# A change to a kernel

A Trainium2 kernel in raw Bass. Each change is traced through the code before it is run; then its result is given, and at the end why.

## The inputs

From the reference program:

~~~python
kernel_name = 'mk_macaron_d1_jaxref_r8_90a7e0'
_drawn_inputs = setup_inputs
def setup_inputs(seed: int=0):
    np.random.seed(seed)
    _w = jnp.asarray
    def _L0_attn_setup():
        import jax, jax.numpy as jnp
        import numpy as np
        N_HEAD = 16
        EPS = 1e-05
        ROPE_BASE = 10000.0
        key = jax.random.key(seed)
        ks = jax.random.split(key, 6)
        B, T, C = (2, 256, 128)
        s = 0.02
        return {'x': jax.random.normal(ks[0], (B, T, C), dtype=jnp.float32), 'wq': jax.random.normal(ks[1], (C, C), dtype=jnp.float32) * s, 'wk': jax.random.normal(ks[2], (C, C), dtype=jnp.float32) * s, 'wv': jax.random.normal(ks[3], (C, C), dtype=jnp.float32) * s, 'wproj': jax.random.normal(ks[4], (C, C), dtype=jnp.float32) * s, 'g_rms': jnp.ones((C // N_HEAD,), dtype=jnp.float32)}
    _L0_attn_in = _L0_attn_setup()
    def _L0_ffn_setup():
        import jax, jax.numpy as jnp
        import numpy as np
        D_MODEL, D_FF, N_EXP = (128, 512, 8)
        key = jax.random.key(seed)
        ks = jax.random.split(key, 8)
        s = lambda fan_in: 1.0 / np.sqrt(fan_in)
        x = jax.random.normal(ks[0], (4, 256, D_MODEL), dtype=jnp.float32)
        Wr = jax.random.uniform(ks[1], (N_EXP, D_MODEL), jnp.float32, -s(D_MODEL), s(D_MODEL))
        br = jax.random.uniform(ks[2], (N_EXP,), jnp.float32, -s(D_MODEL), s(D_MODEL))
        W1 = jax.random.uniform(ks[3], (N_EXP, D_FF, D_MODEL), jnp.float32, -s(D_MODEL), s(D_MODEL))
        b1 = jax.random.uniform(ks[4], (N_EXP, D_FF), jnp.float32, -s(D_MODEL), s(D_MODEL))
        W2 = jax.random.uniform(ks[5], (N_EXP, D_MODEL, D_FF), jnp.float32, -s(D_FF), s(D_FF))
        b2 = jax.random.uniform(ks[6], (N_EXP, D_MODEL), jnp.float32, -s(D_FF), s(D_FF))
        return {'x': x, 'Wr': Wr, 'br': br, 'W1': W1, 'b1': b1, 'W2': W2, 'b2': b2}
    _L0_ffn_in = _L0_ffn_setup()
    _d = {'L0_attn_x': _L0_attn_in['x'], 'L0_attn_wq': _L0_attn_in['wq'], 'L0_attn_wk': _L0_attn_in['wk'], 'L0_attn_wv': _L0_attn_in['wv'], 'L0_attn_wproj': _L0_attn_in['wproj'], 'L0_attn_g_rms': _L0_attn_in['g_rms'], 'L0_ffn_Wr': _L0_ffn_in['Wr'], 'L0_ffn_br': _L0_ffn_in['br'], 'L0_ffn_W1': _L0_ffn_in['W1'], 'L0_ffn_b1': _L0_ffn_in['b1'], 'L0_ffn_W2': _L0_ffn_in['W2'], 'L0_ffn_b2': _L0_ffn_in['b2']}
    _x0 = _d['L0_attn_x']
    _d['L0_attn_x'] = jax.random.normal(jax.random.fold_in(jax.random.key(seed), 1), (16, 256, 128), dtype=_x0.dtype)
    del _x0
    return _d
def setup_inputs(seed=0):
    import zlib
    import numpy as np
    out = dict(_drawn_inputs(seed))
    spreads = {'L0_attn_g_rms': (1.0, 0.6)}
    factors = {'L0_attn_wq': 6.196, 'L0_attn_wk': 8.0, 'L0_attn_wv': 5.443, 'L0_attn_wproj': 5.307}
    for name, (base, spread) in spreads.items():
        noise = np.random.default_rng([zlib.crc32(name.encode()), seed]).standard_normal(out[name].shape)
        drawn = base * np.exp(spread * noise) if base else spread * noise
        out[name] = jnp.asarray(drawn.astype(out[name].dtype))
    for name, factor in factors.items():
        out[name] = (out[name] * factor).astype(out[name].dtype)
    return out
~~~

## The kernel

This version passes the check below. Parts that the changes do not touch are left out, as marked.

~~~python
import concourse.bass as bass
from concourse import mybir
from contextlib import ExitStack
import numpy as np
P = 128
SEQ_TILES = 2
N_SEQ = 16
N_TILES = N_SEQ * SEQ_TILES
T = SEQ_TILES * P
N_HEAD = 16
HD = P // N_HEAD
N_EXP = 8
D_FF = 512
FC = D_FF // P
EPS = 1e-5
S_TILES = N_TILES + N_EXP - 1
N_PAIR = N_TILES // 2
CH = 4
N_CHUNK = N_TILES // CH
GH = 4
# ... lines 21 to 53 left out
CAP = N_TILES * P + P
R_X2 = 15
ROUTE_LOTS = ((0, 18), (18, 26), (26, 32))
# ... lines 57 to 67 left out
FULL = ROUTE_LOTS[1][1] - N_EXP + 1
# ... lines 69 to 73 left out
LAST = {"moments": 4, "variance": 5, "inverse": 6, "logits": 6, "hot": 7, "seen": 8, "rank": 10, "place": 9,
# ... lines 75 to 77 left out
def program(nc, x, wqkvT, wpT, g_rms, wrT, br, w1T, b1, w2T, b2,
            ident, before, ones, expert_rank, tile_start, rope_cos, rope_sin, out):
    F32, F32R, I32, BF16 = mybir.dt.float32, mybir.dt.float32r, mybir.dt.int32, mybir.dt.bfloat16
    ALU, ACT, AX = mybir.AluOpType, mybir.ActivationFunctionType, mybir.AxisListType.X
# ... lines 82 to 90 left out
    with ctx:
        def sb(name, shape, dt=F32):
            return ctx.enter_context(nc.sbuf_tensor(name, shape, dt))
# ... lines 94 to 109 left out
        Unit = sb("Unit", [P, P])
        Wr = sb("Wr", [P, N_EXP])
        Wr32 = sb("Wr32", [P, 32])
# ... lines 113 to 119 stand in the diff
        G8 = sb("G8", [P, HD])
        Cos = sb("Cos", [P, SEQ_TILES, HD])
        Sin = sb("Sin", [P, SEQ_TILES, HD])
# ... lines 123 to 126 left out
        Dm = sb("Dm", [P, N_TILES])
        Var = sb("Var", [P, N_TILES])
        LnVar = sb("LnVar", [P, N_TILES])
# ... lines 130 to 137 stand in the diff
        Pad = sb("Pad", [P, N_EXP])
        PadI = sb("PadI", [P, N_EXP], I32)
        End = sb("End", [P, N_EXP])
# ... lines 141 to 152 left out
        OffF = sb("OffF", [P, S_TILES])
        OffI = sb("OffI", [P, S_TILES], I32)
        Counts = sb("Counts", [P, N_EXP])
# ... lines 156 to 162 stand in the diff
        ModF = sb("ModF", [P, N_TILES], BF16)
        DivF = sb("DivF", [P, N_TILES], BF16)
        Col = sb("Col", [P, P, 2], BF16)
        Tile = sb("Tile", [P, S_TILES, 2], BF16)
        FromEnd = sb("FromEnd", [P, N_TILES], BF16)
        Row = sb("Row", [P, 1])
        AtCol = sb("AtCol", [P, N_PAIR, P, 2], BF16)
# ... lines 170 to 176 stand in the diff
        Xs2 = AtCol[:].rearrange("p b d i -> p (b d i)").bitcast(F32)[:, 0:R_X2 * ROW].rearrange("p (u r) -> p u r", r=ROW)
        Xr = sb("Xr", [P, 2, P])
# ... lines 179 to 198 left out
        Smax = sb("Smax", [P, 2, SEQ_TILES, P])
        NmaxT = sb("NmaxT", [P, 2, T], F32R)
# ... lines 201 to 208 stand in the diff
        route_in = sem("route_in")
        b1_in = sem("b1_in")
# ... lines 211 to 237 left out
        lot_out = [sem(f"lot_out{i}") for i in range(len(ROUTE_LOTS))]
# ... lines 239 to 245 left out
        totals_ready = sem("totals_ready")
        after_ready = sem("after_ready")
# ... lines 248 to 252 left out
        tok_ps = sem("tok_ps")
        tok_ready = sem("tok_ready")
# ... lines 255 to 292 left out
        exp_ready = sem("exp_ready")
        rden_ready = sem("rden_ready")
# ... lines 295 to 301 stand in the diff
        STATS_AT = {(-3, 1)[c - 2] if c < 4 else 8 * c - 26: c + 2 for c in range(2, N_CHUNK)}
        ROOT_AT = {(-2, 2)[c - 2] if c < 4 else 8 * c - 23: c + 2 for c in range(2, N_CHUNK)}
        POOL_LOTS = 6
        GATHER_AT = {}
        for j in range(GROUPS[1], N_TILES):
            GATHER_AT.setdefault(GATHER_STEP[j - GROUPS[1]], []).append(j)
# ... lines 308 to 314 stand in the diff
        def seq(n, lead):
            b, r = divmod(n + lead, N_GRP)
# ... lines 317 to 337 left out
        use7["rank", len(ROUTE_LOTS) - 1] = len(use7) + 1
        rank_sems = {i: (filled6, emptied6, use6["rank", i]) for i in RANK_AT.values()}
        rank_sems[len(ROUTE_LOTS) - 1] = filled7, emptied7, use7["rank", len(ROUTE_LOTS) - 1]
# ... lines 341 to 358 left out
        def count(first, n, u):
            return len([t for t in range(first, n + 1) if t % R_YS == u])
        @block.sync
        def _(sp):
            for dst, src in ((I, ident), (Wr, wrT)):
                sp.dma_start(dst[:], src).then_inc(turn_in, 16)
# ... lines 365 to 371 stand in the diff
            half = N_EXP * D_FF // 2
            sp.dma_start(W1[:, 0:half], w1T[:, 0:half]).then_inc(w1_in, 16)
            sp.wait_ge(const_done, N_CONST)
# ... lines 375 to 378 left out
            sp.dma_start(B2[:], b2.partition_broadcast(P)).then_inc(b2_in, 16)
            sp.dma_start(W1[:, half:], w1T[:, half:]).then_inc(w1_in, 16)
            for a in (0, half):
                sp.dma_start(W2[:, a:a + half], w2T[:, a:a + half]).then_inc(w2_in, 16)
            def late_loads():
                for dst, src in ((G8, g_rms.partition_broadcast(P)), (Cos, rope_cos), (Sin, rope_sin)):
                    sp.dma_start(dst[:], src).then_inc(rope_in, 16)
                sp.dma_start(Wqkv[:, 0:2 * P], wqkvT[:, 0:2 * P]).then_inc(rope_in, 16)
                sp.dma_start(Wqkv[:, 2 * P + N_EXP:3 * P + N_EXP], wqkvT[:, 2 * P:3 * P]).then_inc(rope_in, 16)
                for g in range(N_GRP):
                    for h in range(GH):
                        at = 2 * GH * HD * (g // 2) + 2 * HD * h + HD * (g % 2)
                        sp.dma_start(Wp[at:at + HD, 0:P], wpT[HD * (GH * g + h):HD * (GH * g + h + 1), :]).then_inc(wp_in, 16)
# ... lines 392 to 403 left out
            def fetch_tile(t):
# ... lines 405 to 407 left out
                first = sp.value_load(OffI[0:1, t:t + 1], min_val=0, max_val=N_EXP * CAP)
                sp.dma_start(Xs2[:, t % R_X2, :], slots[ds(first, P), :]).then_inc(x2_in[t % R_X2], 16)
            sp.wait_ge(offs_ready, 1)
            for i in range(2):
                sp.wait_ge(lot_out[i], 16 * (ROUTE_LOTS[i][1] - ROUTE_LOTS[i][0]))
# ... lines 413 to 415 left out
            for e in range(N_EXP):
                first = sp.value_load(SentI[0:1, e:e + 1], min_val=0, max_val=N_EXP * CAP - P)
                sp.dma_start(slots[ds(first, P), :], Sent[:]).then_inc(sent_out, 16)
            sp.wait_ge(offs_ready, 2)
            sp.wait_ge(sent_out, 16 * (N_EXP + 1))
            sp.wait_ge(lot_out[2], 16 * (ROUTE_LOTS[2][1] - ROUTE_LOTS[2][0]))
# ... lines 422 to 425 left out
        @block.gpsimd
        def _(pool):
# ... lines 428 to 434 stand in the diff
            nc.gpsimd.memset(HL[:, :, :, :, :, 3, :].rearrange("p u q t h d -> p (u q t h) d").bitcast(F32), 0.0).then_inc(const_done, 1)
            nc.gpsimd.memset(Vg[:], 0.0).then_inc(const_done, 1)
            nc.gpsimd.iota(Region[:], [[CAP, N_EXP]], channel_multiplier=0, allow_small_or_imprecise_dtypes=True).then_inc(const_done, 1)
            nc.gpsimd.iota(Id[:], [[P, N_TILES]], channel_multiplier=1).then_inc(const_done, 1)
            nc.gpsimd.memset(Sent[:], 0.0).then_inc(const_done, 1)
            pool.wait_ge(const_done, 12)
            nc.gpsimd.iota(Sent[:, P + 2:P + 3].bitcast(I32), [[0, 1]], base=N_TILES * P, channel_multiplier=0).then_inc(const_done, 1)
            nc.gpsimd.memset(Vg[:].rearrange("p u t k c -> p (u t k) c")[:, :, 0:GH * 32]
# ... lines 443 to 449 stand in the diff
                    pool.wait_ge(y_ready, t - R_XS + 1)
                pool.indirect_dma_start(
                    Xs[:, u, 0:P + 2], None, rows,
                    bass.IndirectOffsetOnAxis(ap=TokI[:, t:t + 1], axis=0),
# ... lines 454 to 457 left out
            def place(i, j):
                if j == ROUTE_LOTS[i][0]:
# ... lines 460 to 477 left out
            def lot_layernorm(i):
# ... lines 479 to 485 left out
                pt(Dm[:, r], St[:, r, 1], St[:, r, 4], ALU.subtract)
# ... lines 487 to 489 left out
                pt(Dm[:, r], Dm[:, r], Dm[:, r], ALU.mult).then_inc(lot_terms, 1)
                ps(Mean[:, r], Mean[:, r], 0.5, None, ALU.mult)
                ps(Var[:, r], Var[:, r], 1.0 / P, EPS, ALU.mult, ALU.add)
                pool.wait_ge(lot_terms, done + 2)
                ps(Dm[:, r], Dm[:, r], 0.25, None, ALU.mult).then_inc(lot_terms, 1)
                pool.wait_ge(lot_terms, done + 3)
                pt(Var[:, r], Var[:, r], Dm[:, r], ALU.add).then_inc(ln_var, 1)
            def rope(b, tt):
# ... lines 498 to 504 left out
                nc.gpsimd.tensor_tensor(Rot[:, u, :, tt, :].rearrange("p q (h d) -> p q h d", d=HD), heads,
                                        RopeA[:, tt].unsqueeze(2).to_broadcast([P, 2, N_HEAD, HD]), ALU.mult)
                half = HD // 2
                swapped = RotB[:, :, tt, :].rearrange("p q (h d) -> p q h d", d=HD)
                for a, c in ((0, half), (half, 0)):
                    last = nc.gpsimd.tensor_tensor(swapped[:, :, :, a:a + half], heads[:, :, :, c:c + half],
                                                   RopeB[:, tt, :, a:a + half].unsqueeze(2).to_broadcast([P, 2, N_HEAD, half]),
                                                   ALU.mult)
                last.then_inc(rot_terms, 1)
                if tt == 1:
                    j = SEQ_TILES * b
                    pool.wait_ge(std_ready, lot(j))
                    nc.gpsimd.tensor_tensor(Lg[:, j:j + SEQ_TILES, :], QkRaw[:, u, :, 2 * P:2 * P + N_EXP],
                                            Std[:, j:j + SEQ_TILES].unsqueeze(2).to_broadcast([P, SEQ_TILES, N_EXP]),
                                            ALU.mult).then_inc(logit_in, 1)
                pool.wait_ge(rot_terms, 2 * b + tt + 1)
                nc.gpsimd.tensor_tensor(Rot[:, u, :, tt, :], Rot[:, u, :, tt, :], RotB[:, :, tt, :], ALU.add).then_inc(rot_ready, 1)
            def split(b):
# ... lines 523 to 536 left out
                for qk, lo in LOW:
                    hl = HL[:, u, qk].rearrange("p t h s d -> p (t h) s d")
                    last = nc.gpsimd.tensor_tensor(hl[:, :, lo, :], Rn[:, u, n * qk:n * qk + n],
                                                   hl[:, :, 0, :].bitcast(F32), ALU.subtract)
                last.then_inc(hl_ready, 1)
            def lot_logits():
                r = slice(*ROUTE_LOTS[0])
                shape = [P, r.stop - r.start, N_EXP]
                pool.wait_ge(ln_rstd, N_LOT + 2)
                nc.gpsimd.tensor_tensor(NegMr[:, r], Mean[:, r], Rstd[:, r], ALU.mult).then_inc(lg_terms, 1)
                pool.wait_ge(emptied7, use7["proj", r.stop // SEQ_TILES - 1])
                nc.gpsimd.tensor_tensor(Lg[:, r], Lg[:, r], Rstd[:, r].unsqueeze(2).to_broadcast(shape), ALU.mult).then_inc(lg_terms, 1)
                pool.wait_ge(lg_terms, 2)
                nc.gpsimd.tensor_scalar(NegMr[:, r], NegMr[:, r], -1.0, None, ALU.mult).then_inc(ln_shift, 1)
                nc.gpsimd.tensor_tensor(Lg[:, r], Lg[:, r], Br[:].unsqueeze(1).to_broadcast(shape), ALU.add).then_inc(lg_ready, 1)
            def step(n):
# ... lines 553 to 562 left out
                if n == POOL_NORM_AT:
                    lot_layernorm(N_LOT + 1)
                if n == POOL_LOGITS_AT:
# ... lines 566 to 574 stand in the diff
                if t + R_XS < S_TILES:
                    gather(t + R_XS)
                for j in EARLY_LOADS.get(t, ()):
# ... lines 578 to 588 left out
            for i in range(2):
                for j in range(*ROUTE_LOTS[i]):
                    place(i, j)
            nc.gpsimd.drain()
            last = list(range(*ROUTE_LOTS[2]))
# ... lines 594 to 599 left out
        def _(pe):
            def turn_chunk(c):
# ... lines 602 to 604 left out
                for u in range(CH):
                    last = nc.tensor.transpose(PS[:, TURN_BANKS[c % len(TURN_BANKS)], u * P:(u + 1) * P], X[:, CH * c + u, :], I[:])
# ... lines 607 to 613 left out
            def turn_logits(r):
                pe.wait_ge(lgT_ready, r + 1)
                for u in range(CH):
                    last = nc.tensor.transpose(PS[:, LG_BANKS[r], u * P:(u + 1) * P], LgT[:, r, u * P:(u + 1) * P], I[:])
# ... lines 618 to 631 stand in the diff
                bank = rank_bank(i)
                pe.wait_ge(emptied, use - 1)
# ... lines 634 to 650 stand in the diff
                def x_transpose(t):
                    n = K0 + t
                    pe.wait_ge(xr_ready, n + 1)
# ... lines 654 to 657 left out
                    nc.tensor.transpose(PS[:, xt_bank(n), 0:P], Xr[:, n % 2, :], I[:]).then_inc(xsT_ps, 1)
# ... lines 659 to 686 left out
                for t in range(S_TILES + 1):
                    if k:
                        for n in DRAIN_FIRST.get(t, ()):
                            step(n)
                        if t == LAST["rank"]:
                            rank(len(ROUTE_LOTS) - 1)
# ... lines 693 to 712 left out
            def fill_const(count):
                for _ in range(count):
                    nc.tensor.matmul(PS[:, 7, :], Col[:, :, 0], Col[:].rearrange("p c i -> p (c i)").unsqueeze(1).to_broadcast([P, 2, 2 * P]),
                                     start=True, stop=True)
# ... lines 717 to 723 left out
            def qk_transpose(m):
                b, g = divmod(m, N_GRP)
                u = b % 2
                heads = slice(GH * g, GH * (g + 1))
# ... lines 728 to 732 left out
                for qk in range(2):
                    for tt in range(SEQ_TILES):
                        v = HL[:, u, qk, tt, heads].bitcast(F32).rearrange("p h s d -> p (h s d)")
                        last = nc.tensor.transpose(PS[:, 7, qk * T + tt * P:qk * T + (tt + 1) * P], v, I[:])
                last.then_inc(filled7, 1)
            def max_scores(m, pair):
# ... lines 739 to 749 left out
                for tt in range(SEQ_TILES):
                    for h in (2 * pair, 2 * pair + 1):
                        rows = slice(32 * h, 32 * h + SPLIT)
# ... lines 753 to 763 left out
            def scores(m):
# ... lines 765 to 769 left out
                for c in range(SEQ_TILES):
                    for h in range(GH):
                        rows = slice(32 * h, 32 * h + SPLIT + 1)
# ... lines 773 to 776 left out
            def values(m):
# ... lines 778 to 783 left out
                for c in range(SEQ_TILES):
                    for h in range(GH):
                        at = (GH * 32 + HD + 1) * g + 32 * h - (HD + 1) * (g % 2)
                        last = nc.tensor.matmul(PS[32 * h:32 * h + 32, 6, 0:T], weights[:, c, at:at + 32], Pt[:, m % 2, h, c, :],
# ... lines 788 to 790 left out
            def y_transpose(b):
                pe.wait_ge(emptied6, use6["yu", 2 * b + 1])
                for tt in range(SEQ_TILES):
                    for p in range(2):
                        at = (2 * tt + p) * P
                        last = nc.tensor.transpose(PS[:, 7, at:at + P], YuT[:, (2 * b + p) % N_GRP, tt * P:(tt + 1) * P], I[:])
                last.then_inc(filled7, 1)
            def turn(n):
# ... lines 799 to 801 left out
                if b >= 0:
                    pe.wait_ge(emptied7, use7["yb", b])
                    for tt in range(SEQ_TILES):
                        last = nc.tensor.transpose(PS[:, 7, tt * P:(tt + 1) * P], Yn[:, tt, :], I[:])
                if c >= 0:
                    pe.wait_ge(xn_seq, c + 1)
                    for tt in range(SEQ_TILES):
                        last = nc.tensor.transpose(PS[:, 7, T + tt * P:T + (tt + 1) * P], XN[:, SEQ_TILES * (c % 2) + tt, :], I[:])
                last.then_inc(filled7, 1)
            def project(b):
                pe.wait_ge(emptied7, use7["turn", N_GRP * b + 7])
                for tt in range(SEQ_TILES):
                    last = nc.tensor.matmul(PS[:, 7, tt * (P + N_EXP):(tt + 1) * (P + N_EXP)], YnT[:, tt * P:(tt + 1) * P], Wp[:],
                                            start=True, stop=True)
                last.then_inc(filled7, 1)
            def wp_turn():
                pe.wait_ge(wp_in, 16 * N_HEAD)
                pe.wait_ge(y_ready, SINGLE)
                nc.tensor.transpose(PS[:, 7, 0:P], Wp[:, 0:P], I[:]).then_inc(wpT_ps, 1)
# ... lines 821 to 857 left out
            pe.wait_ge(const_done, 1)
            fill_const(8)
            pe.wait_ge(turn_in, 16 * 2)
            pe.wait_ge(unit_ready, 1)
            nc.tensor.matmul(PS[:, 5, 0:N_EXP], Unit[:], Wr[:], start=True, stop=True).then_inc(wr_sum, 1)
            for c in range(6):
                turn_chunk(c)
                if c < 4:
                    fill_const(1)
            pe.wait_ge(wr_centred, 1)
            logits(0)
            turn_chunk(6)
# ... lines 870 to 882 stand in the diff
            experts(0)
            pe.wait_ge(y_ready, S_TILES)
# ... lines 885 to 888 left out
        def _(act):
            def copy(dst, src):
                return nc.scalar.activation(dst, src, ACT.Copy)
# ... lines 892 to 905 left out
            def ids():
                act.wait_ge(at_tile, 1)
                act.wait_ge(const_done, N_CONST)
                nc.scalar.activation(Ids[:, :, 1, :, :], AtTile[:], ACT.Copy, scale=Row[:, 0:1]).then_inc(ids_ready, 1)
            def experts(k):
# ... lines 911 to 938 left out
                def run():
                    x_evacuate(0)
                    for t in range(S_TILES):
                        if k:
                            for n in DRAIN_FIRST.get(t, ()):
                                step(n)
                            if t == LAST["inverse"]:
                                inverse_deviation(N_LOT + len(ROUTE_LOTS))
# ... lines 947 to 1071 left out
        def _(dve):
            def link(ins):
                links[0] += 1
                ins.then_inc(step_done, 1)
                dve.wait_ge(step_done, links[0])
            links = [0]
            tt_, ts_ = nc.vector.tensor_tensor, nc.vector.tensor_scalar
# ... lines 1079 to 1091 left out
            def variance(i):
# ... lines 1093 to 1097 left out
                ts_(Var[:, r], Var[:, r], 1.0 / P, EPS, ALU.mult, ALU.add).then_inc(ln_var, 1)
# ... lines 1099 to 1101 left out
            def row_shift(i):
                r = slice(*ROUTE_LOTS[i - 1]) if i else slice(0, N_TILES)
                dve.wait_ge(ln_rstd, N_LOT + 1 + i if i else 1)
                nc.vector.scalar_tensor_tensor(out=NegMr[:, r], in0=Mean[:, r], scalar=-1.0, in1=Rstd[:, r],
                                               op0=ALU.mult, op1=ALU.mult).then_inc(ln_shift, 1)
# ... lines 1107 to 1117 left out
            def pick(r):
# ... lines 1119 to 1122 left out
                link(tt_(Hot[:, r], ranks, over_experts(Mx[:, r]), ALU.is_equal))
            def seen(r):
                for e in range(N_EXP):
                    last = nc.vector.tensor_tensor_scan(Seen[:, r, e], OneCol[:, r], Hot[:, r, e], 0.0, ALU.mult, ALU.add)
                return last
            def slot_numbers(r, groups=()):
                shape = [P, r.stop - r.start, N_EXP]
                if groups:
                    a, b, c = groups
                    for k, (lo, hi) in enumerate(((0, a), (a, b), (b, c))):
                        last = tt_(Place[:, lo:hi], Seen[:, lo:hi], Bases[:, k].unsqueeze(1).to_broadcast([P, hi - lo, N_EXP]), ALU.add)
# ... lines 1134 to 1136 left out
                    link(tt_(Far, Place[:, b:c], Limit[:].unsqueeze(1).to_broadcast(far), ALU.is_ge))
                    tt_(Lg[:, a:c], Lg[:, a:c], Jump[:, 0].unsqueeze(1).to_broadcast(past), ALU.mult)
                    link(tt_(Far, Far, Jump[:, 1].unsqueeze(1).to_broadcast(far), ALU.mult))
                    link(tt_(Place[:, a:c], Place[:, a:c], Lg[:, a:c], ALU.add))
                    link(tt_(Place[:, b:c], Place[:, b:c], Far, ALU.add))
                else:
                    link(tt_(Place[:, r], Seen[:, r], Base[:].unsqueeze(1).to_broadcast(shape), ALU.add))
                link(tt_(Place[:, r], Place[:, r], Hot[:, r], ALU.mult))
                link(nc.vector.tensor_reduce(SlotF[:, r], Place[:, r], AX, ALU.add))
                return nc.vector.tensor_copy(SlotI[:, r], SlotF[:, r])
            def whole_tiles(counts, up):
                shift = P.bit_length() - 1
                link(ts_(PadI[:], counts, float(P - 1 if up else 0), None, ALU.add))
                link(ts_(PadI[:], PadI[:], shift, shift, ALU.logical_shift_right, ALU.logical_shift_left))
                link(nc.vector.tensor_copy(Pad[:], PadI[:]))
            def ends():
                link(nc.vector.tensor_tensor_scan(End[:], OneCol[:, 0:N_EXP], Pad[:], 0.0, ALU.mult, ALU.add))
            def tile_experts(a, b, into):
# ... lines 1155 to 1157 left out
                link(nc.vector.tensor_reduce(ExpF[:, a:b], ExpC[:, a:b], AX, ALU.add))
                return ts_(into[:, a:b], ExpF[:, a:b], float(N_EXP - 1), None, ALU.min)
            def tile_offsets(a, b):
                shape = [P, b - a, N_EXP]
                link(tt_(ExpC[:, a:b], ExpC[:, a:b], Gap[:].unsqueeze(1).to_broadcast(shape), ALU.mult))
                link(nc.vector.tensor_reduce(OffF[:, a:b], ExpC[:, a:b], AX, ALU.add))
                link(tt_(OffF[:, a:b], OffF[:, a:b], Start[:, 0:b - a], ALU.add))
            def lot_logits(i):
                r = slice(*ROUTE_LOTS[i])
# ... lines 1167 to 1169 left out
            def lot_seen(i):
                a, b = ROUTE_LOTS[i]
                link(seen(slice(a, b)))
                if i == 0:
                    run = nc.vector.tensor_copy(Run[:, 0, :], Seen[:, b - 1, :])
                else:
                    run = tt_(Run[:, i, :], Run[:, i - 1, :], Seen[:, b - 1, :], ALU.add)
                run.then_inc(totals_ready, 1)
            def lot_take(i):
# ... lines 1179 to 1181 left out
                if i == len(ROUTE_LOTS) - 1:
# ... lines 1183 to 1187 left out
            def lot_place(i):
                filled, emptied, use = rank_sems[i]
                dve.wait_ge(emptied, use)
                slot_numbers(slice(*ROUTE_LOTS[i])).then_inc(lot_ready, 1)
            def full_table():
                whole_tiles(Counts[:], False)
                ends()
                link(ts_(Gap[:], Pad[:], -1.0, float(CAP), ALU.mult, ALU.add))
# ... lines 1196 to 1199 left out
                link(ts_(End[:], End[:], float(FULL * P), None, ALU.min))
                nc.vector.tensor_copy(Done[:, 0:1], End[:, 0:1])
                link(tt_(Done[:, 1:N_EXP], End[:, 1:N_EXP], End[:, 0:N_EXP - 1], ALU.subtract))
            def rest_ends():
                whole_tiles(Counts[:], True)
                link(tt_(Pad[:], Pad[:], Done[:, 0:N_EXP], ALU.subtract))
                ends()
            def rest_gaps():
                link(tt_(Gap[:], Done[:, 1:N_EXP + 1], Done[:, 0:N_EXP], ALU.subtract))
                link(tt_(Gap[:], Gap[:], Pad[:], ALU.subtract))
                link(ts_(Gap[:], Gap[:], float(CAP), None, ALU.add))
            def rest_experts():
                tile_experts(FULL, S_TILES, Exp2I).then_inc(slots_ready, 1)
            def rest_offsets():
                dve.wait_ge(slots_ready, 3)
                tile_offsets(FULL, S_TILES)
                ts_(OffI[:, FULL:S_TILES], OffF[:, FULL:S_TILES], Done[:, 0:1], float(N_EXP * CAP), ALU.add, ALU.min)\
                    .then_inc(offs_ready, 1)
            def route():
                every = slice(0, N_TILES)
                for r in range(2):
                    half = slice(r * N_TILES // 2, (r + 1) * N_TILES // 2)
                    dve.wait_ge(logits_ps, r + 1)
                    last = tt_(Lg[:, half].rearrange("p (i u) e -> p u i e", u=CH),
# ... lines 1224 to 1235 stand in the diff
                link(ts_(PadsI[:], PadsI[:], shift, shift, ALU.logical_shift_right, ALU.logical_shift_left))
                link(nc.vector.tensor_copy(Ends[:], PadsI[:]))
                nc.vector.tensor_copy(Pads[:, 0], Ends[:, 0])
                link(tt_(Pads[:, 1:3], Ends[:, 1:3], Ends[:, 0:2], ALU.subtract))
                link(nc.vector.tensor_tensor_scan(Ends[:].rearrange("p k e -> p (k e)"), OneCol[:, 0:3 * N_EXP],
                                                  Pads[:].rearrange("p k e -> p (k e)"), 0.0, ALU.mult, ALU.add))
                nc.vector.scalar_tensor_tensor(out=Base[:], in0=Ends[:, 0], scalar=-1.0, in1=Pads[:, 0],
                                               op0=ALU.add, op1=ALU.subtract)
                tt_(Jump[:], Ends[:, 1:3], Pads[:, 1:3], ALU.subtract)
# ... lines 1245 to 1247 left out
                link(tt_(Jump[:], Jump[:], Ends[:, 0:2], ALU.subtract))
                link(slot_numbers(every, GROUPS))
                ts_(Mod[:], SlotI[:], P - 1, None, ALU.bitwise_and)
                link(ts_(Div[:], SlotI[:], P.bit_length() - 1, None, ALU.logical_shift_right))
                nc.vector.tensor_copy(ModF[:], Mod[:])
                dve.wait_ge(const_done, N_CONST)
                link(nc.vector.tensor_copy(DivF[:], Div[:]))
                def pairs(v):
                    return v.rearrange("p (b i) -> p b i", i=2).unsqueeze(2)
                wide = [P, N_PAIR, S_TILES, 2]
# ... lines 1258 to 1276 stand in the diff
                dve.wait_ge(b1_ready, 1)
                dve.wait_ge(b2_in, 16)
                ts_(B2[:], B2[:], 0.5, None, ALU.mult).then_inc(b2_ready, 1)
                dve.wait_ge(b2_ready, 1)
            def experts(k):
                K0 = k * S_TILES
                def scale(t):
# ... lines 1284 to 1288 left out
                    ts_(Xr[:, n % 2, :], xs[:, u, 0:P], xs[:, u, P:P + 1], xs[:, u, P + 1:P + 2],
                        ALU.mult, ALU.add).then_inc(xr_ready, 1)
# ... lines 1291 to 1299 left out
                def relu(t):
# ... lines 1301 to 1305 left out
                    for c in range(2, FC):
                        last = ts_(HsT[:, n % 2, c, :], PS[:, h_bank(n) + 1, (c - 2) * P:(c - 1) * P],
                                   Bs[:, n % 2, c:c + 1], 0.0, ALU.add, ALU.max)
                    last.then_inc(hB_ready, 1)
                def output(t):
# ... lines 1311 to 1319 left out
                    nc.vector.scalar_tensor_tensor(out=Ys[:, n % R_YS, :], in0=PS[:, y_bank(n), 0:P], scalar=0.5, in1=xs,
                                                   op0=ALU.mult, op1=ALU.add).then_inc(y_ready, 1)
# ... lines 1322 to 1357 left out
            def rope_tables():
                half = HD // 2
                dve.wait_ge(rope_in, 16 * 5)
                for qk in range(2):
                    scale = HD ** -0.5 if qk == 0 else 1.0
                    for a, c in ((0, half), (half, 0)):
                        wide = [P, SEQ_TILES, half]
                        g_same = G8[:, a:a + half].unsqueeze(1).to_broadcast(wide)
                        g_swap = G8[:, c:c + half].unsqueeze(1).to_broadcast(wide)
                        nc.vector.scalar_tensor_tensor(out=RopeA[:, :, qk, a:a + half], in0=Cos[:, :, a:a + half],
                                                       scalar=scale, in1=g_same, op0=ALU.mult, op1=ALU.mult)
                        last = nc.vector.scalar_tensor_tensor(out=RopeB[:, :, qk, a:a + half], in0=Sin[:, :, a:a + half],
                                                              scalar=scale, in1=g_swap, op0=ALU.mult, op1=ALU.mult)
# ... lines 1371 to 1380 left out
            def sums(b):
# ... lines 1382 to 1385 left out
                nc.vector.tensor_reduce(Ss[:, u], Sq[:, u].rearrange("p q t (h d) -> p (q t h) d", d=HD),
                                        AX, ALU.add).then_inc(ss_sum, 1)
                dve.wait_ge(ss_sum, b + 1)
                ts_(Ss[:, u], Ss[:, u], 1.0 / HD, EPS, ALU.mult, ALU.add).then_inc(ss_ready, 1)
            def normalise(b):
# ... lines 1391 to 1396 left out
                tt_(Rn[:, u], Rot[:, u].rearrange("p q t (h d) -> p (q t h) d", d=HD),
                    Rr[:, u].unsqueeze(2).to_broadcast([P, n, HD]), ALU.mult).then_inc(rn_ready, 1)
# ... lines 1399 to 1405 left out
            def maxima(m, pair):
# ... lines 1407 to 1410 left out
                at = 64 * pair + g
                nc.vector.tensor_reduce(Smax[:, b % 2, :, at:at + 33:32].rearrange("p t h -> p h t"),
                                        PS[:, max_bank(m, pair):max_bank(m, pair) + 2, :].rearrange("p h (t s) -> p h t s", s=T),
                                        AX, ALU.max).then_inc(smax_ready, 1)
            def y_normalise(b):
# ... lines 1416 to 1421 left out
                tt_(Yn[:].rearrange("p t (n j d) -> p (t n) j d", j=2, d=HD), yb[:, :, :, 0:HD],
                    Rden[:].unsqueeze(3).to_broadcast([P, SEQ_TILES * N_HEAD // 2, 2, HD]), ALU.mult)\
                    .then_inc(emptied7, 1)
            def residual(b):
# ... lines 1426 to 1433 left out
                stats(slice(SEQ_TILES * b, SEQ_TILES * b + SEQ_TILES), stats_done)
            def step(n):
# ... lines 1436 to 1464 left out
                if n in HOT_AT:
                    if HOT_AT[n] == 0:
                        dve.wait_ge(lg_ready, 1)
                    one_hot(slice(*ROUTE_LOTS[HOT_AT[n]]))
                if n in PICK_AT:
                    pick(slice(*ROUTE_LOTS[PICK_AT[n]]))
# ... lines 1471 to 1474 left out
            def last_lot(t):
                i = len(ROUTE_LOTS) - 1
                r = slice(*ROUTE_LOTS[i])
# ... lines 1478 to 1485 left out
                if t == LAST["seen"]:
# ... lines 1487 to 1502 left out
            dve.wait_ge(turn_in, 16 * 2)
            dve.wait_ge(wr_sum, 1)
            nc.vector.scalar_tensor_tensor(out=Wr32[:, 0:N_EXP], in0=PS[:, 5, 0:N_EXP], scalar=-1.0 / P, in1=Wr[:],
                                           op0=ALU.mult, op1=ALU.add).then_inc(wr_centred, 1)
# ... lines 1507 to 1515 stand in the diff
            route()
            experts(0)
# ... lines 1518 to 1521 left out
def kernel(**inputs):
# ... lines 1523 to 1534 left out
    arrays = {
# ... lines 1536 to 1540 left out
        "br": lay(a["br"]),
# ... lines 1542 to 1546 left out
        "before": (row[:, None] < row[None, :]).astype(np.float32),
        "ones": np.ones((P, P), np.float32),
# ... lines 1549 to 1559 left out
~~~

## The check

Each version is built for the chip and then run in the instruction-level simulator with its race detector on. The run must end, and the outputs must be finite and agree with the reference within bounds. A version can fail by a data race, a semaphore race, a deadlock, NaN or inf, wrong values, a read of memory that it has not written, or a refusal by the build. The simulator fills memory that was never written with NaN and refuses most reads of bytes that still belong to an earlier tile.

## Change 1, to the kernel above

~~~diff
--- before.py
+++ after.py
@@ -113,7 +113,10 @@
         Br = sb("Br", [P, N_EXP])
         I = sb("I", [P, P])
         Before = sb("Before", [P, P])
-        Ones = sb("Ones", [P, P])
+        Ahead = sb("Ahead", [P, P], BF16)
+        Ones = sb("Ones", [P, P], BF16)
+        Ranks32 = sb("Ranks32", [P, 2, S_TILES], BF16)
+        Fresh = sb("Fresh", [P, N_EXP, N_TILES], BF16)
         Rank = sb("Rank", [P, N_EXP])
         Start = sb("Start", [P, S_TILES])
         Region = sb("Region", [P, N_EXP])
@@ -130,8 +133,9 @@
         Std = sb("Std", [P, N_TILES])
         XnT = sb("XnT", [P, 2, T])
         Lg = sb("Lg", [P, N_TILES, N_EXP])
-        Hot = sb("Hot", [P, N_TILES, N_EXP])
-        Seen = sb("Seen", [P, N_TILES, N_EXP])
+        HotE = sb("HotE", [P, N_EXP, N_TILES])
+        SeenE = sb("SeenE", [P, N_EXP, N_TILES], BF16)
+        Hot, Seen = (e_major[:].rearrange("p e j -> p j e") for e_major in (HotE, SeenE))
         Mx = sb("Mx", [P, N_TILES])
         OneCol = sb("OneCol", [P, N_TILES])
         Base = sb("Base", [P, N_EXP])
@@ -156,7 +160,7 @@
         SentI = sb("SentI", [P, N_EXP], I32)
         Gap = sb("Gap", [P, N_EXP])
         Done = sb("Done", [P, N_EXP + 1])
-        Run = sb("Run", [P, len(ROUTE_LOTS), N_EXP])
+        Run = sb("Run", [P, len(ROUTE_LOTS), N_EXP], BF16)
         Place = sb("Place", [P, N_TILES, N_EXP])
         Mod = sb("Mod", [P, N_TILES], I32)
         Div = sb("Div", [P, N_TILES], I32)
@@ -170,7 +174,6 @@
         AtTile = sb("AtTile", [P, N_PAIR, S_TILES, 2], BF16)
         ExpC2 = AtTile[:].rearrange("p b t i -> p (b t i)")[:, 0:S_TILES * 3 * N_EXP].rearrange("p (t x) -> p t x", x=3 * N_EXP)
         Ids = sb("Ids", [P, N_PAIR, 2, S_TILES, 2], BF16)
-        TokLo = sb("TokLo", [P, S_TILES])
         TokF = sb("TokF", [P, S_TILES])
         TokI = sb("TokI", [P, S_TILES], I32)
         Xs = sb("Xs", [P, R_XS, ROW])
@@ -201,8 +204,9 @@
         YuT = sb("YuT", [P, N_GRP, T])
         Rden = sb("Rden", [P, SEQ_TILES * N_HEAD // 2, 2])
         Yn = sb("Yn", [P, SEQ_TILES, P])
-        Far, After = Yn[:, 0, :].rearrange("p (j e) -> p j e", e=N_EXP), Yn[:, 1, :]
+        Far, After = Yn[:, 0, :].rearrange("p (j e) -> p j e", e=N_EXP), Yn[:, 1, 0:P // 2].bitcast(BF16)
         YnT = sb("YnT", [P, T])
+        NotBefore = YnT[:, 0:P]
         PS = pb("PS", [P, 8, 512])
         x_in = [sem(f"x_in{c}") for c in range(N_CHUNK)]
         turn_in = sem("turn_in")
@@ -295,7 +299,7 @@
         const_done = sem("const_done")
         block = ctx.enter_context(nc.Block())
         N_ALL = N_SEQ * N_GRP
-        N_CONST = 16
+        N_CONST = 21
         END = N_ALL + 5
         LOT = [None, slice(0, 2), slice(2, CH)] + [slice(CH * c, CH * c + CH) for c in range(1, N_CHUNK)]
         LN = [slice(0, N_TILES)] + LOT[1:] + [slice(a, b) for a, b in ROUTE_LOTS]
@@ -308,7 +312,7 @@
         def lot(j):
             return 1 if j < 2 else 2 + j // CH if j >= CH else 2
         TURN_BANKS, LGT_BANKS, LG_BANKS = (0, 1, 4), (2, 3), (6, 5)
-        COL_TILES = N_TILES // 2
+        COL_TILES = N_TILES // 4
         HIGH, LOW = ((0, slice(0, 3, 2)), (1, slice(0, 2))), ((0, 1), (1, 2))
         def group(m):
             return 0 <= m < N_ALL
@@ -365,7 +369,7 @@
             for c in range(N_CHUNK):
                 a, b = c * CH, (c + 1) * CH
                 sp.dma_start(X[:, a:b, :], x_tiles[:, a:b, :]).then_inc(x_in[c], 16)
-            for dst, src in ((Ones, ones), (Br, br.partition_broadcast(P)), (Before, before),
+            for dst, src in ((Before, before), (Br, br.partition_broadcast(P)),
                              (Rank, expert_rank), (Start, tile_start.rearrange("a t -> (a t)").partition_broadcast(P))):
                 sp.dma_start(dst[:], src).then_inc(route_in, 16)
             sp.dma_start(B1rows[:], b1.rearrange("(r p) -> r p", p=P)).then_inc(b1_in, 16)
@@ -428,7 +432,7 @@
             nc.gpsimd.iota(Col[:], [[1, P], [0, 2]], channel_multiplier=0, allow_small_or_imprecise_dtypes=True).then_inc(const_done, 1)
             nc.gpsimd.iota(Tile[:], [[1, S_TILES], [0, 2]], channel_multiplier=0, allow_small_or_imprecise_dtypes=True).then_inc(const_done, 1)
             nc.gpsimd.memset(XX[:, :, ROW:ROW_STEP], 0.0).then_inc(const_done, 1)
-            nc.gpsimd.iota(FromEnd[:], [[-1, N_TILES]], base=N_TILES, channel_multiplier=0, allow_small_or_imprecise_dtypes=True).then_inc(const_done, 1)
+            nc.gpsimd.iota(FromEnd[:], [[P, N_TILES]], base=-N_TILES * P, channel_multiplier=0, allow_small_or_imprecise_dtypes=True).then_inc(const_done, 1)
             nc.gpsimd.iota(Row[:], [[0, 1]], channel_multiplier=1, allow_small_or_imprecise_dtypes=True).then_inc(const_done, 1)
             nc.gpsimd.memset(Xs[:], 0.0).then_inc(const_done, 1)
             nc.gpsimd.memset(Smax[:], 0.0).then_inc(const_done, 1)
@@ -443,7 +447,19 @@
                              .rearrange("p n (h r) -> p n h r", r=32)[:, :, :, HD:HD + 1], 1.0).then_inc(const_done, 1)
             nc.gpsimd.memset(Zero[:], 0.0).then_inc(const_done, 1)
             nc.gpsimd.memset(HL[:, :, 1, :, :, 3, 0:1].rearrange("p u t h d -> p u (t h) d").bitcast(F32), 1.0).then_inc(const_done, 1)
+            nc.gpsimd.memset(Ones[:], 1.0).then_inc(const_done, 1)
+            nc.gpsimd.memset(Ranks32[:, 0, :], float(N_TILES)).then_inc(const_done, 1)
+            nc.gpsimd.memset(Ranks32[:, 1, :], 0.0).then_inc(const_done, 1)
+            nc.gpsimd.memset(Fresh[:], 1.0).then_inc(const_done, 1)
+            pool.wait_ge(const_done, N_CONST - 1)
+            nc.gpsimd.memset(Fresh[:, :, 0:1], 0.0).then_inc(const_done, 1)
             pool.wait_ge(const_done, N_CONST)
+            pool.wait_ge(route_in, 16 * 4)
+            pool.wait_ge(turn_in, 16 * 2)
+            nc.gpsimd.tensor_scalar(NotBefore, Before[:], -1.0, 1.0, ALU.mult, ALU.add).then_inc(after_ready, 1)
+            nc.gpsimd.tensor_copy(Ahead[:], Before[:]).then_inc(after_ready, 1)
+            pool.wait_ge(after_ready, 1)
+            nc.gpsimd.tensor_tensor(After, NotBefore, I[:], ALU.subtract).then_inc(after_ready, 1)
             def gather(t):
                 u = t % R_XS
                 if t >= R_XS:
@@ -566,9 +582,9 @@
                     lot_logits()
                 if n == DRAIN_AT:
                     nc.gpsimd.drain()
-            pool.wait_ge(tok_ready, 1)
             for c in range(N_CHUNK):
                 pool.wait_ge(rows_out[c], 16)
+            pool.wait_ge(tok_ready, 1)
             for t in range(R_XS):
                 gather(t)
             for t in range(S_TILES):
@@ -618,14 +634,14 @@
                 last.then_inc(logits_ps, 1)
             def totals():
                 pe.wait_ge(totals_ready, 1)
-                pe.wait_ge(after_ready, 1)
+                pe.wait_ge(after_ready, 3)
                 first, second, every = (Seen[:, j - 1, :] for j in GROUPS)
                 nc.tensor.matmul(PS[:, 3, 0:2 * N_EXP], Ones[:], Seen[:, GROUPS[0] - 1:GROUPS[1]:GROUPS[1] - GROUPS[0], :], start=True, stop=True)
                 nc.tensor.matmul(PS[:, 3, 2 * N_EXP:3 * N_EXP], Ones[:], every, start=True, stop=True)
-                nc.tensor.matmul(PS[:, 3, 3 * N_EXP:4 * N_EXP], Before[:], first, start=True, stop=True)
+                nc.tensor.matmul(PS[:, 3, 3 * N_EXP:4 * N_EXP], Ahead[:], first, start=True, stop=True)
                 for at, ahead, own in ((4, first, second), (5, second, every)):
                     nc.tensor.matmul(PS[:, 3, at * N_EXP:(at + 1) * N_EXP], After, ahead, start=True, stop=False)
-                    last = nc.tensor.matmul(PS[:, 3, at * N_EXP:(at + 1) * N_EXP], Before[:], own, start=False, stop=True)
+                    last = nc.tensor.matmul(PS[:, 3, at * N_EXP:(at + 1) * N_EXP], Ahead[:], own, start=False, stop=True)
                 last.then_inc(counts_ps, 1)
             def rank(i):
                 filled, emptied, use = rank_sems[i]
@@ -634,17 +650,18 @@
                 pe.wait_ge(totals_ready, i + 2)
                 if i:
                     nc.tensor.matmul(PS[:, bank, 0:N_EXP], Ones[:], Run[:, i - 1, :], start=True, stop=False)
-                last = nc.tensor.matmul(PS[:, bank, 0:N_EXP], Before[:], Seen[:, ROUTE_LOTS[i][1] - 1, :], start=(i == 0), stop=True)
+                last = nc.tensor.matmul(PS[:, bank, 0:N_EXP], Ahead[:], Seen[:, ROUTE_LOTS[i][1] - 1, :], start=(i == 0), stop=True)
                 last = nc.tensor.matmul(PS[:, bank, N_EXP:2 * N_EXP], Ones[:], Run[:, i, :], start=True, stop=True)
                 last.then_inc(filled, 1)
             def invert():
+                nc.tensor.matmul(PS[:, 3, 0:2 * S_TILES], Ones[:], Ranks32[:].rearrange("p a t -> p (a t)"), start=True, stop=False)
                 pe.wait_ge(ids_ready, 2)
                 for j in range(N_TILES):
                     if j % COL_TILES == 0:
                         pe.wait_ge(at_col, j // COL_TILES + 1)
                     last = nc.tensor.matmul(PS[:, 3, 0:2 * S_TILES], AtCol[:, j // 2, :, j % 2],
                                             Ids[:, j // 2, :, :, j % 2].rearrange("p a t -> p (a t)"),
-                                            start=(j == 0), stop=(j == N_TILES - 1))
+                                            start=False, stop=(j == N_TILES - 1))
                 last.then_inc(tok_ps, 1)
             def experts(k):
                 K0 = k * S_TILES
@@ -870,13 +887,13 @@
             turn_chunk(7)
             turn_logits(0)
             logits(1)
-            pe.wait_ge(route_in, 16 * 5)
+            pe.wait_ge(route_in, 16 * 4)
             pe.wait_ge(b1_in, 16)
             nc.tensor.transpose(PS[:, 4, 0:N_EXP * FC], B1rows[:], I[0:N_EXP * FC, 0:N_EXP * FC]).then_inc(b1_ps, 1)
             turn_logits(1)
             fill_const(14)
             totals()
-            fill_const(22)
+            fill_const(36)
             invert()
             fill_const(18)
             pe.wait_ge(w2_in, 16 * 2)
@@ -1224,12 +1241,13 @@
                                PS[:, LG_BANKS[r], :].rearrange("p (u i x) -> p u i x", u=CH, i=CH)[:, :, :, 0:N_EXP],
                                Rstd[:, half].rearrange("p (i u) -> p u i", u=CH).unsqueeze(3).to_broadcast([P, CH, CH, N_EXP]),
                                ALU.mult)
-                dve.wait_ge(route_in, 16 * 5)
+                dve.wait_ge(route_in, 16 * 4)
                 link(last)
                 link(tt_(Lg[:], Lg[:], Br[:].unsqueeze(1).to_broadcast([P, N_TILES, N_EXP]), ALU.add))
                 one_hot(every)
                 pick(every)
-                seen(every).then_inc(totals_ready, 1)
+                nc.vector.tensor_tensor_scan(SeenE[:].rearrange("p e j -> p (e j)"), Fresh[:].rearrange("p e j -> p (e j)"),
+                                             HotE[:].rearrange("p e j -> p (e j)"), 0.0, ALU.mult, ALU.add).then_inc(totals_ready, 1)
                 dve.wait_ge(counts_ps, 1)
                 shift = P.bit_length() - 1
                 link(ts_(PadsI[:].rearrange("p k e -> p (k e)"), PS[:, 3, 0:3 * N_EXP], float(P - 1), None, ALU.add))
@@ -1258,19 +1276,16 @@
                 tt_(AtTile[:], Tile[:].unsqueeze(1).to_broadcast(wide), pairs(DivF[:]).to_broadcast(wide), ALU.is_equal).then_inc(at_tile, 1)
                 dve.wait_ge(at_tile, 1)
                 tt_(Ids[:, :, 0, :, :], AtTile[:], pairs(FromEnd[:]).to_broadcast(wide), ALU.mult).then_inc(ids_ready, 1)
-                half = [P, N_PAIR // 2, P, 2]
-                for b in (slice(0, N_PAIR // 2), slice(N_PAIR // 2, N_PAIR)):
+                half = [P, COL_TILES // 2, P, 2]
+                for b in (slice(c, c + COL_TILES // 2) for c in range(0, N_PAIR, COL_TILES // 2)):
                     tt_(AtCol[:, b], Col[:].unsqueeze(1).to_broadcast(half),
                         pairs(ModF[:])[:, b].to_broadcast(half), ALU.is_equal).then_inc(at_col, 1)
+                dve.wait_ge(tok_ps, 1)
+                nc.vector.tensor_reduce(TokI[:], PS[:, 3, 0:2 * S_TILES].rearrange("p (a t) -> p t a", a=2), AX, ALU.add).then_inc(tok_ready, 1)
                 wide = [P, S_TILES, len(GROUPS) * N_EXP]
                 dve.wait_ge(ids_ready, 2)
                 link(tt_(ExpC2, Ends[:].rearrange("p k e -> p (k e)").unsqueeze(1).to_broadcast(wide),
                          Start[:].unsqueeze(2).to_broadcast(wide), ALU.is_le))
-                dve.wait_ge(tok_ps, 1)
-                link(nc.vector.tensor_copy(TokLo[:], PS[:, 3, S_TILES:2 * S_TILES]))
-                link(nc.vector.scalar_tensor_tensor(out=TokF[:], in0=PS[:, 3, 0:S_TILES], scalar=-float(P), in1=TokLo[:],
-                                                    op0=ALU.mult, op1=ALU.add))
-                ts_(TokI[:], TokF[:], float(N_TILES * P), None, ALU.add).then_inc(tok_ready, 1)
                 link(nc.vector.tensor_reduce(ExpF[:], ExpC2, AX, ALU.add))
                 link(nc.vector.tensor_copy(ExpI[:], ExpF[:]))
                 ts_(ExpI[:], ExpI[:], N_EXP - 1, None, ALU.bitwise_and).then_inc(slots_ready, 1)
@@ -1507,9 +1522,6 @@
             for c in range(N_CHUNK):
                 dve.wait_ge(x_in[c], 16)
                 stats(slice(CH * c, CH * c + CH), stats_done)
-            dve.wait_ge(route_in, 16 * 5)
-            link(tt_(After, Ones[:], Before[:], ALU.subtract))
-            tt_(After, After, I[:], ALU.subtract).then_inc(after_ready, 1)
             layernorm(0)
             row_shift(0)
             nc.vector.tensor_copy(WrC, Wr32[:, 0:N_EXP]).then_inc(wr_centred, 1)
~~~

### Trace

1. The diff, hunk by hunk.
 - SBUF: `Ones` becomes BF16. `Ahead`, `Ranks32` [P,2,39] and `Fresh` [P,8,32] are new BF16 buffers.
 - `Hot`/`Seen` become views of `HotE`/`SeenE` (the latter BF16), `Run` becomes BF16, and `TokLo` goes.
 - `After` is a BF16 bitcast of 64 fp32 columns of `Yn[:, 1]`. `NotBefore` is `YnT[:, 0:P]`.
 - `N_CONST` goes 16→21 and `COL_TILES` 16→8.
 - SP makes four `route_in` loads instead of five.
 - Pool: `FromEnd` holds new values, five memsets are added, and `NotBefore`, `Ahead` and `After` are built with three `after_ready` increments. The `tok_ready` wait moves behind `rows_out`.
 - PE: `totals` and `rank` use `Ahead`. `invert` gains a matmul into bank 3 ahead of its wait. Fill goes 22→36.
 - DVE: one scan over 256 elements, four `at_col` pieces, and one reduce into `TokI`. The building of `After` is removed.

2. `const_done`. The printed Pool increments are seven up to `Smax`, five up to `Sent` (12, matching `wait_ge(const_done, 12)`), then `Sent` iota, `Vg` ones, `Zero`, `HL`: 16. The additions are `Ones`, two halves of `Ranks32`, and `Fresh`: 20, which equals `N_CONST - 1`. Then `Fresh[:, :, 0:1]` makes 21. The overlapping rewrite of `Fresh` is therefore ordered behind the first memset, and the count agrees.

3. `route_in`. The loads are Before, Br, Rank and Start: 64. The printed waits on PE, DVE and Pool are `16 * 4`. Could Pool's new wait deadlock against SP's `wait_ge(const_done, N_CONST)`? SP issues the four loads before that wait, and Pool's 21 increments come before its own `route_in` wait. There is no cycle.

4. `After`. The old value is 1 - Before - I, that is row > column. The new one is `NotBefore` = 1 - Before, then minus `I`, the same 0/1 matrix. Pool waits `turn_in` 32 for `I`.
 Can `wait_ge(after_ready, 1)` be met by the `Ahead` copy rather than by `NotBefore`? Both are issued on Pool, `NotBefore` first. Each core takes its share in order, and an increment follows completion on all eight cores, so `Ahead` cannot complete before `NotBefore`. PE waits for 3 before reading either matrix. That also covers `Ones`, since Pool passed `const_done` 21 first.

5. BF16 exactness. `Seen` and `Run` count at most 32 per partition, which is exact. `FromEnd` runs 128·j - 4096: -4096 at j=0, -2048 at j=16, -128 at j=31, each a small integer times 128 and so exact. `Ranks32` half 0 gives 128·32 = 4096 through `Ones`, which restores the base. Adding the other half, with the row number, gives the token id. The arithmetic is right.

6. `at_col`. `COL_TILES // 2` = 4 and `N_PAIR` = 16, so the slices start at 0, 4, 8 and 12, giving four increments. `invert` waits 1 at j=0, 2 at j=8, 3 at j=16 and 4 at j=24. Tile j=8 is pair 4, which is the first of the second slice. This agrees.

7. The scan of `Fresh`. DVE reads all 256 elements of `Fresh`, which Pool writes. What orders the two? In `route`, the printed waits before the scan are `logits_ps` and `route_in` 64. Neither printed line leads back to Pool's 20th and 21st increments, because SP issues those loads before its own `const_done` wait and PE waits only `const_done` 1. DVE's own `dve.wait_ge(const_done, N_CONST)` comes after `Div`, later than the scan. The scan's `totals_ready` goes to PE, whose `after_ready` wait follows it. The bodies of `layernorm`, `logits` and `one_hot` are partly left out, so a hidden link cannot be excluded. On the printed lines, nothing orders this read.

8. Bank 3 in `totals` and `invert`. `totals` writes `PS[:, 3, 0:48]` and ends with `last.then_inc(counts_ps, 1)`. DVE then waits `counts_ps` 1 and reads `PS[:, 3, 0:3 * N_EXP]` into `PadsI`.
 The PE stream is printed without gaps: `totals()`, `fill_const(36)`, `invert()`. `fill_const` has no wait and writes bank 7. The first line of `invert` is now `nc.tensor.matmul(PS[:, 3, 0:2 * S_TILES], Ones[:], ...start=True`, covering columns 0 to 77, and `pe.wait_ge(ids_ready, 2)` comes after it.
 Is anything left that makes PE wait for DVE's read? The `totals_ready` and `after_ready` waits precede the counts. `ids_ready` and `at_col` come after the new write. Nothing else stands between.

9. The same place in the earlier version. The first write to bank 3 in `invert` followed `ids_ready` 2. DVE's share of that is incremented only after `AtTile`, `Div` and `slot_numbers`, all behind its reads of the counts. That wait closed the write-after-read, and the new matmul has moved in front of it.
 The 36 fill matmuls only add time, not an order. DVE's read of columns 0:24 and PE's write of columns 0:78 touch the same bytes on all partitions of one bank. The Trainium skill's PSUM page says the hardware neither arbitrates nor stalls two engines on one bank and quadrant, and that software must guard by bank and quadrant with a semaphore.

10. The end of that bank. The `TokI` reduce waits `tok_ps` 1, which follows the last accumulating matmul, and the group has one `start=True`. The reduce adds fp32 values into an int32 output, and the values are integers. Whether the builder objects to an integer output of an add reduction is not settled by a printed line. No other fault shows in the tail: `ExpC2` aliases `AtTile`, and its `ids_ready` 2 wait is kept.

11. Weighing. The bank 3 write is unordered with the `PadsI` read on every schedule, and all the deciding PE lines are printed. The `Fresh` read is a second unordered pair, subject to hidden lines. A refusal over the integer reduce is possible but unsupported. If the fills delay the write long enough, the values would come out right, but the race detector looks for order rather than luck. The forecast is a data race, met at `invert`'s first matmul or already at the scan.

Verdict before the run: it fails with a data race (chance of passing: 6 in 100).

### Result

The version was refused by the build.

~~~text
ValueError: Not accumulating in float32! This might be a precision bug. Fix or silence `with nc.allow_low_precision(reason=...):`
  line 1569, in kernel: program(nc, *args, out)
  line 1088, in program: @block.vector
  line 1528, in _: route()
  line 1284, in route: nc.vector.tensor_reduce(TokI[:], PS[:, 3, 0:2 * S_TILES].rearrange("p (a t) -> p t a", a=2), AX, ALU.add).then_inc(tok_ready, 1)
~~~

## Trying a fix

The builder refuses an add reduction that does not accumulate in float32. Its route frame, line 1284, shows the new tensor_reduce with ALU.add from PS into TokI, declared I32. Change 1 replaced arithmetic in TokLo and TokF, with TokI as a plain last output, by this reduction. A repair needs a float32 destination: reduce into TokF, link, then copy to TokI and raise tok_ready there. Other printed add reductions have fp32 outputs. Two orders are also missing. The Ones matmul now precedes ids_ready and may overwrite bank 3 before DVE reads counts; at_tile is the earlier DVE signal behind those reads, so the matmul stays ahead of ids_ready. The scan reads Fresh before any printed DVE wait for N_CONST, which must precede it.

~~~diff
--- before.py
+++ after.py
@@ -655,4 +655,5 @@
                 last.then_inc(filled, 1)
             def invert():
+                pe.wait_ge(at_tile, 1)
                 nc.tensor.matmul(PS[:, 3, 0:2 * S_TILES], Ones[:], Ranks32[:].rearrange("p a t -> p (a t)"), start=True, stop=False)
                 pe.wait_ge(ids_ready, 2)
@@ -1247,4 +1248,5 @@
                 one_hot(every)
                 pick(every)
+                dve.wait_ge(const_done, N_CONST)
                 nc.vector.tensor_tensor_scan(SeenE[:].rearrange("p e j -> p (e j)"), Fresh[:].rearrange("p e j -> p (e j)"),
                                              HotE[:].rearrange("p e j -> p (e j)"), 0.0, ALU.mult, ALU.add).then_inc(totals_ready, 1)
@@ -1282,5 +1284,6 @@
                         pairs(ModF[:])[:, b].to_broadcast(half), ALU.is_equal).then_inc(at_col, 1)
                 dve.wait_ge(tok_ps, 1)
-                nc.vector.tensor_reduce(TokI[:], PS[:, 3, 0:2 * S_TILES].rearrange("p (a t) -> p t a", a=2), AX, ALU.add).then_inc(tok_ready, 1)
+                link(nc.vector.tensor_reduce(TokF[:], PS[:, 3, 0:2 * S_TILES].rearrange("p (a t) -> p t a", a=2), AX, ALU.add))
+                nc.vector.tensor_copy(TokI[:], TokF[:]).then_inc(tok_ready, 1)
                 wide = [P, S_TILES, len(GROUPS) * N_EXP]
                 dve.wait_ge(ids_ready, 2)
~~~

TokF receives the sum in float32 and the linked copy converts whole numbers of at most 4096. Waiting for at_tile puts the bank 3 write behind the count reads, and DVE needs nothing from invert to raise it. Pool raises const_done without waiting for DVE's scan, so neither wait should close a cycle. The risk left is in unprinted uses of the BF16 buffers or of the aliased YnT and Yn, which the refusal kept from being checked. Chance of passing: 82 in 100.

The patched version passed the check.

The run confirms the three edits together; neither the two waits nor the reduce was run alone, and the patched version was not run on a chip. The patch cures the refusal and keeps the `Ones` matmul ahead of `ids_ready`. DVE raises `at_tile` later than its count reads, so the matmul waits for somewhat more than those reads. "A repair needs a float32 destination" is too strict: the message also names `nc.allow_low_precision`, which was not tried. "Other printed add reductions have fp32 outputs" is partly a guess: `OffF` shows its dtype, but the declarations of `SlotF`, `ExpF` and `Ss` are left out.

## Why change 1 failed

The message gives the deciding rule: an add reduction whose output is not float32 is refused unless low precision is explicitly allowed. Before the change, the last step into the int32 buffer was an elementwise `ts_` adding `float(N_TILES * P)`, which is not an accumulation. The change folded the sum and the conversion into one reduce.

What the int32 output would have held was not run.

On a chip. The build refuses this version, so no program exists and nothing reaches a chip.

The trace in hindsight. The forecast in step 11 went wrong. Step 10 saw the integer output and left the question open; step 11 called a refusal "possible but unsupported" and forecast a data race instead. The printed kernel gives a hint: two other add reduces whose results end as integers convert in a later instruction, `tensor_reduce(SlotF[:, r], ...)` before `tensor_copy(SlotI[:, r], SlotF[:, r])`, and `tensor_reduce(ExpF[:], ExpC2, AX, ALU.add)` before `tensor_copy(ExpI[:], ExpF[:])`. A build refusal also precedes any race report, so the forecast of a race was wrong on order too.

The races named in steps 7 to 9 were never simulated in the failing version. The patched version orders both pairs, with `pe.wait_ge(at_tile, 1)` ahead of the bank 3 matmul and `dve.wait_ge(const_done, N_CONST)` ahead of the scan that reads `Fresh`, so its pass does not show what the race detector would have reported.

To carry over. When a change introduces an add `tensor_reduce` or gives one a different output, look up that output's dtype: an output that is not float32, such as int32 here, is refused at build without `allow_low_precision`. Rank such a refusal ahead of any race, because the simulator never starts.
